# A change to a kernel

A Trainium2 kernel in raw Bass. Each change is traced through the code before it is run; then its result is given, and at the end why.

## The inputs

From the reference program:

~~~python
kernel_name = 'mk_xattn_seq_d2_seqx_r4_2d4f19'
~~~

The reference program's inputs, by name, type and shape:

~~~text
x: float32 [16, 100, 512]
ctx_2048: float32 [16, 361, 512]
mask_Bx1xSxS2_ff0: float32 [16, 1, 100, 361]
mask_BxS2_bf1: bool [16, 361]
L0_xattn_Wq: float32 [512, 512]
L0_xattn_bq: float32 [512]
L0_xattn_Wk: float32 [512, 128]
L0_xattn_bk: float32 [128]
L0_xattn_Wv: float32 [512, 128]
L0_xattn_bv: float32 [128]
L0_xattn_Wo: float32 [512, 512]
L0_xattn_bo: float32 [512]
L0_xattn_gamma: float32 [512]
L0_xattn_beta: float32 [512]
L1_xattn_Wq: float32 [512, 512]
L1_xattn_Wk: float32 [512, 512]
L1_xattn_Wv: float32 [512, 512]
L1_xattn_Wo: float32 [512, 512]
L1_xattn_ln_gamma: float32 [512]
L1_xattn_ln_beta: float32 [512]
L1_xattn_gate: float32 [1]
~~~

## The kernel

This version passes the check below. Parts that the changes do not touch are left out, as marked.

~~~python
from contextlib import ExitStack
import concourse.bass as bass
from concourse import mybir
F32 = mybir.dt.float32
F32R = mybir.dt.float32r
U8 = mybir.dt.uint8
ALU = mybir.AluOpType
ACT = mybir.ActivationFunctionType
P = 128
BIG = 3.0e38
def wait_from(engine, semaphore, count):
    if not isinstance(count, int) or count > 0:
        engine.wait_ge(semaphore, count)
def two_layer_cross_attention(nc, x_rows, x_cols, ctx_rows, ctx_cols, mask0, mask1,
                              wq0, wk0, wv0, wo0, wq1, wk1, wv1, wo1, columns, rows, identity, repeat, out):
    NB, T, D = x_rows.shape
    S = ctx_rows.shape[1]
    C = D // P
    KVH, HD0 = 8, 16
    GR = D // (KVH * HD0)
    HD1 = 32
    SC = 3
    SP = -(-S // SC)
    SE = S + (S & 1)
    SW = 364
    NH = 48
# ... lines 27 to 31 left out
    NPR = 6
# ... lines 33 to 35 left out
    with ExitStack() as ctx:
        def sb(name, shape, dt=F32):
            return ctx.enter_context(nc.sbuf_tensor(name, shape, dt))
        def sem(name):
            return ctx.enter_context(nc.semaphore(name))
        WQ0 = sb("WQ0", [P, C, D])
        WO0 = sb("WO0", [P, C, D])
        WQ1 = sb("WQ1", [P, C, D])
        WO1 = sb("WO1", [P, C, D])
        WK0h, WK0l = sb("WK0h", [P, C, P], F32R), sb("WK0l", [P, C, P], F32R)
        WV0h, WV0l = sb("WV0h", [P, C, P], F32R), sb("WV0l", [P, C, P], F32R)
        WK1h, WK1l = sb("WK1h", [P, C, D], F32R), sb("WK1l", [P, C, D], F32R)
        WV1h, WV1l = sb("WV1h", [P, C, D], F32R), sb("WV1l", [P, C, D], F32R)
        COLS = sb("COLS", [P, GR + 1 + 2 * C])
        BQ0, BK0, G1, B1 = (COLS[:, 0:GR], COLS[:, GR:GR + 1], COLS[:, GR + 1:GR + 1 + C],
                            COLS[:, GR + 1 + C:GR + 1 + 2 * C])
        ROWS = sb("ROWS", [P, P + 3 * D + 1])
        BV0, BO0, G0, B0 = (ROWS[:, 0:P], ROWS[:, P:P + D], ROWS[:, P + D:P + 2 * D], ROWS[:, P + 2 * D:P + 3 * D])
        GT = ROWS[:, P + 3 * D:P + 3 * D + 1]
        ident = sb("ident", [P, P])
        mhalf = sb("mhalf", [P, SC])
        AT = sb("AT", [P, C, SW])
        TH, TL = sb("TH", [P, C, SW], F32R), sb("TL", [P, C, SW], F32R)
# ... lines 59 to 65 stand in the diff
        KHL = sb("KHL", [P, 2, SW], F32R)
        V0T = sb("V0T", [P, SC * SP])
        K0S = sb("K0S", [P, 4, SW], F32R)
        V0P = sb("V0P", [P, SC, KVH, 3 * HD0])
        XT = sb("XT", [P, C, T])
        QHL = sb("QHL", [P, 2, GR, T], F32R)
        Q1S = sb("Q1S", [P, NJ, C, T], F32R)
        RP = sb("RP", [P, 2, P], F32R)
        Q0S = sb("Q0S", [P, 4, GR, T], F32R)
        MK0, MU, MK1 = sb("MK0", [P, S]), sb("MU", [P, S], U8), sb("MK1", [P, S])
        PR = sb("PR", [P, NPR, SW])
        MN, SM = sb("MN", [P, NH]), sb("SM", [P, NH])
# ... lines 78 to 83 left out
        SX = sb("SX", [P, C, P])
        RI = SX[:, :, :].rearrange("p a b -> p (a b)")
        OT = sb("OT", [P, C, T])
# ... lines 87 to 93 stand in the diff
        k1_scr = nc.dram_tensor("k1_scr", (2, 2, P, 2, SW), F32, kind="Internal").ap()
        q_scr = nc.dram_tensor("q_scr", (2, P, GR * T), F32, kind="Internal").ap()
        SCO = ctx.enter_context(nc.psum_tensor("SCO", [P, 3, 512], F32))
        TP = ctx.enter_context(nc.psum_tensor("TP", [P, 2, 512], F32))
        OA = ctx.enter_context(nc.psum_tensor("OA", [P, 512], F32))
        PJ = ctx.enter_context(nc.psum_tensor("PJ", [P, 2, 512], F32))
# ... lines 100 to 102 left out
        l_ct, l_nat, l_xt, l_xn = sem("l_ct"), sem("l_nat"), sem("l_xt"), sem("l_xn")
        l_mk0, l_mk1 = sem("l_mk0"), sem("l_mk1")
        kst, kld, qld = ([sem(f"{n}{par}") for par in range(2)] for n in ("kst", "kld", "qld"))
        k1st, k1ld = ([sem(f"{n}{half}") for half in range(2)] for n in ("k1st", "k1ld"))
        qst, ost, l_id = sem("qst"), sem("ost"), sem("l_id")
        rep_id, rep_mm, rep_act, rep_dve = sem("rep_id"), sem("rep_mm"), sem("rep_act"), sem("rep_dve")
        k0w_h, v0w_h, k1w_h, v1w_h = sem("k0w_h"), sem("v0w_h"), sem("k1w_h"), sem("v1w_h")
        k0w_l, v0w_l, k1w_l, v1w_l, w_q0 = sem("k0w_l"), sem("v0w_l"), sem("k1w_l"), sem("v1w_l"), sem("w_q0")
# ... lines 111 to 119 stand in the diff
        q0_mm, q0_h, q0_l = sem("q0_mm"), sem("q0_h"), sem("q0_l")
        v0_mm, v0_t, v0_tr, v0_ev = sem("v0_mm"), sem("v0_t"), sem("v0_tr"), sem("v0_ev")
        c_st, c_mv, c_ve, c_rs = sem("c_st"), sem("c_mv"), sem("c_ve"), sem("c_rs")
        k1_mm, k1_h, k1_l = sem("k1_mm"), sem("k1_h"), sem("k1_l")
        v1_mm, v1_ev = sem("v1_mm"), sem("v1_ev")
        mk1_a, mk1_b = sem("mk1_a"), sem("mk1_b")
        scored, shifted, prob = sem("scored"), sem("shifted"), sem("prob")
        pt_mm, pt_act, pt_dve = sem("pt_mm"), sem("pt_act"), sem("pt_dve")
        rcp, sums_x = sem("rcp"), sem("sums_x")
        pv, sums_t, inv, attn = sem("pv"), sem("sums_t"), sem("inv"), sem("attn")
        xb, out0_mm, res, y_st, y_mv, y_ve, y_rs = (sem("xb"), sem("out0_mm"), sem("res"), sem("y_st"),
                                                    sem("y_mv"), sem("y_ve"), sem("y_rs"))
        y_n, y_ok, yt_mm, yt_ev = sem("y_n"), sem("y_ok"), sem("yt_mm"), sem("yt_ev")
        q1_mm, q1_h, q1_l, out1_mm, fin = sem("q1_mm"), sem("q1_h"), sem("q1_l"), sem("out1_mm"), sem("fin")
        met_dve, met_pool, met_sp = sem("met_dve"), sem("met_pool"), sem("met_sp")
        def spans(counts):
            ends = {}
            at = 0
            for k in sorted(counts):
# ... lines 139 to 158 stand in the diff
                return pt_dve, DVE_OUTS * b + (p + 3) // 4
# ... lines 160 to 166 left out
        def _(sp):
# ... lines 168 to 198 left out
            def store_keys1(b, m):
                sp.wait_ge(k1_h, 4 * b + m + 1)
                sp.wait_ge(k1_l, 4 * b + m + 1)
                dst = k1_scr[:, m // 2, :, m % 2, :].rearrange("h p s -> p h s")
                sp.dma_start(dst, K1HL[:, m % 2, :, :].bitcast(F32)).then_inc(k1st[m // 2], 16)
            def load_keys1(b, half):
                sp.wait_ge(k1st[half], 32 * b + 32)
                for term in range(4):
                    src = k1_scr[term % 2, half].rearrange("(j d) m f -> d j (m f)", d=HD1)
                    dst = K1S[32 * term:32 * term + 32, :, 2 * half:2 * half + 2, :].bitcast(F32)
                    sp.dma_start(dst.rearrange("d j m s -> d j (m s)"), src).then_inc(k1ld[half], 16)
# ... lines 210 to 233 left out
            sp.wait_ge(wk_c, C)
# ... lines 235 to 241 stand in the diff
                sp.wait_ge(ct_l2, 2 * b + 2)
# ... lines 243 to 245 left out
                sp.dma_start(MU[0:T, :], mask1[b + 1].partition_broadcast(T)).then_inc(l_mk1, 16)
# ... lines 247 to 279 stand in the diff
        @block.tensor
        def _(pe):
            def mm3(dst, wh, wl, xh, xl, start, stop):
                pe.matmul(dst, wh, xh, start=start, stop=False)
                pe.matmul(dst, wl, xh, start=False, stop=False)
                return pe.matmul(dst, wh, xl, start=False, stop=stop)
            def mm3_step(term, dst, wh, wl, xh, xl, start, stop):
                w, x = ((wh, xh), (wl, xh), (wh, xl))[term]
                return pe.matmul(dst, w, x, start=start and term == 0, stop=stop and term == 2)
# ... lines 289 to 313 stand in the diff
                last.then_inc(v0_tr, 1)
# ... lines 315 to 359 left out
            def sums_transposed(b, u):
                dst = OA[:, 2 * T:4 * T] if u < 2 else PJ[:, 1, :]
                pe.wait_ge(sums_x, 3 * b + u + 1)
                for m in range(2 if u < 2 else C):
                    last = pe.transpose(dst[:, m * T:(m + 1) * T], SX[0:T, m, :], ident[0:T, 0:T])
# ... lines 365 to 371 stand in the diff
                    half, c = divmod(i, C)
                    cols = slice(half * (D // 2), (half + 1) * (D // 2))
                    last = pe.matmul(PJ[0:T, 1, cols], OT[:, c, :], WO1[:, c, cols], start=c == 0, stop=c == C - 1)
# ... lines 375 to 379 left out
            def keys1(q, i):
                m, c, term = i // (3 * C), i // 3 % C, i % 3
                cols = slice(m * P, (m + 1) * P)
                last = mm3_step(term, PJ[:, K1_BANK[m], 0:SW], WK1h[:, c, cols], WK1l[:, c, cols], TH[:, c, :],
# ... lines 384 to 399 stand in the diff
            pe.wait_ge(ct_h, 2)
            pe.wait_ge(ct_l2, 2)
            keys0(range(6))
            pe.wait_ge(ct_l, 1)
# ... lines 404 to 417 left out
            last.then_inc(kb_mm, 1)
            pe.wait_ge(wk_g, C)
            for c in range(C):
# ... lines 421 to 452 stand in the diff
                        for G in range(2):
                            pe.wait_ge(kld[G], 32 * b + 32)
                            pe.wait_ge(qld[G], 64 * b + 64)
                        pe.wait_ge(v0_ev, b + 1)
                    for k in (2 * p, 2 * p + 1):
                        if k >= 3 or not first:
                            pe.wait_ge(prob, NH * b + k - 2)
                        score(b, k)
                    if p in PV1_TAIL and not first:
# ... lines 462 to 474 stand in the diff
                        out1(b - 1, range(*OUT1_STEPS[p]))
                    if p >= 2:
                        transpose_probs(b, p - 2)
# ... lines 478 to 518 stand in the diff
                    r = slice(32 * j, 32 * j + 32)
                    for hl in range(2):
                        last = pe.matmul(REP_BANK[j], RP[r, hl, :], QHL[r, hl, :, :].rearrange("p m t -> p (m t)"),
# ... lines 522 to 537 stand in the diff
                        if k >= 35:
# ... lines 539 to 568 stand in the diff
            batch(0, True, True)
            with pe.Fori(1, NB - 1) as b:
# ... lines 571 to 580 left out
        def _(dve):
            def split_ctx(q, c):
                dve.wait_ge(l_ct, 16 * q + 16)
                dve.tensor_copy(TH[:, c, :], AT[:, c, :]).then_inc(ct_h, 1)
# ... lines 585 to 600 stand in the diff
                dve.wait_ge(v0_tr, q + 1)
                dve.tensor_tensor(V0P[0:SP, :, :, HD0:2 * HD0],
                                  bank[0:SP, 0:SC * P].rearrange("p (s h d) -> p s h d", s=SC, h=KVH),
                                  BV0[0:SP, :].rearrange("p (h d) -> p h d", h=KVH).unsqueeze(1)
                                  .to_broadcast([SP, SC, KVH, HD0]), ALU.add)\
                    .then_inc(v0_ev, 1)
            def ctx_stats(q, s):
                if s == 0:
                    dve.wait_ge(l_nat, 32 * q + 32)
                dve.bn_stats(CST[0:SP, s, :], NAT[0:SP, s, :]).then_inc(c_st, 1)
            def ctx_mean(q):
                dve.wait_ge(c_st, 3 * q + 3)
                wait_from(dve, c_ve, q)
                dve.sem_inc(met_dve, 1)
                for s in range(SC):
# ... lines 616 to 623 stand in the diff
            def shift(b, k):
                dve.wait_ge(scored, NH * b + k + 1)
# ... lines 626 to 654 left out
            def unit_outputs(b, u):
# ... lines 656 to 659 left out
                dve.tensor_tensor(dst.rearrange("p c t -> p (c t)"), OA[:, 0:n], RI[:, 0:n], ALU.mult)\
                    .then_inc(attn, 1)
# ... lines 662 to 667 stand in the diff
            dve.memset(V1[:, SC - 1, :], 0.0).then_inc(nat_zero, 1)
            dve.memset(RSB[:, :], 1.0).then_inc(pad_zero, 1)
            dve.memset(ONES[:, :], 1.0).then_inc(pad_zero, 1)
# ... lines 671 to 676 left out
            for c in range(2):
                split_ctx(0, c)
            dve.wait_ge(v0w_h, 1)
# ... lines 680 to 686 stand in the diff
            dve.wait_ge(k0_mm, 1)
            keys0_low(0)
            queries0_low(0)
            dve.wait_ge(kb_mm, 1)
# ... lines 691 to 698 left out
            dve.wait_ge(pool_zero, 3)
# ... lines 700 to 712 stand in the diff
                    if p % 4 == 0 and (p > 0 or not first):
                        if p > 0:
# ... lines 715 to 722 stand in the diff
                        repeat_sums(b - 1, 2)
                    if p == 5 and not first:
# ... lines 725 to 745 stand in the diff
                dve.sem_inc(met_dve, 1)
# ... lines 747 to 751 left out
                dve.wait_ge(y_rs, b + 1)
# ... lines 753 to 763 stand in the diff
                    dve.wait_ge(rep_mm, 4 * b + j + 1)
                    dve.tensor_copy(Q1S[:, j, :, :].rearrange("p m t -> p (m t)"), REP_BANK[j]).then_inc(rep_dve, 1)
                dve.wait_ge(mk1_b, b + 1)
# ... lines 767 to 783 stand in the diff
            batch(NB - 1, False, False)
            probs_out(NB - 1, NPAIR - 3)
            repeat_sums(NB - 1, 2)
            unit_outputs(NB - 1, 2)
            result(NB - 1)
        @block.scalar
# ... lines 790 to 805 stand in the diff
                wait_from(act, pt_mm, NPAIR * b + k // 2 - 2)
                act.activation(PR[0:T, k % NPR, 0:S], SCO[0:T, k % 3, 0:S], ACT.Exp, bias=MN[0:T, k:k + 1],
                               scale=-1.0, accum_out=SM[0:T, k:k + 1]).then_inc(prob, 1)
# ... lines 809 to 822 left out
            def values1(b, s, bank):
                act.wait_ge(v1_mm, 3 * b + s + 1)
                act.activation(V1[0:SP, s, :], bank, ACT.Copy, scale=CRS[0:SP, s:s + 1]).then_inc(v1_ev, 1)
            def keys1_high(b, m, first):
                act.wait_ge(k1_b, 4 * b + m + 1)
                if m >= 2:
                    act.wait_ge(k1st[0], 32 * b + 32)
                elif not first:
                    act.wait_ge(k1st[1], 32 * b)
                act.activation(K1HL[:, m % 2, 0, :], K1F[:, :], ACT.Copy).then_inc(k1_h, 1)
# ... lines 833 to 852 left out
            act.activation(GT, GT, ACT.Tanh).then_inc(gate_t, 1)
            values0_copied(0, SCO[:, 2, :])
            act.wait_ge(l_v1, 16)
# ... lines 856 to 871 stand in the diff
# ... lines 872 to 880 left out
                    if p == 5 and not first:
# ... lines 882 to 922 stand in the diff
            batch(NB - 1, False, False)
            exps(NB - 1, NH - 2)
# ... lines 925 to 929 left out
        def _(pool):
            def split_ctx_low(q):
                pool.wait_ge(ct_h2, q + 1)
                pool.tensor_tensor(TL[:, 2:4, :], AT[:, 2:4, :], TH[:, 2:4, :].bitcast(F32), ALU.subtract)\
                    .then_inc(ct_l, 1)
            def ctx_rstd(q):
                pool.wait_ge(c_mv, 3 * q + 3)
                pool.sem_inc(met_pool, 1)
                pool.tensor_scalar(CVE[0:SP, :], CMV[0:SP, :, 1], EPS1, None, ALU.add).then_inc(c_ve, 1)
                pool.wait_ge(c_ve, q + 1)
# ... lines 940 to 946 stand in the diff
            def keys1_low(b, m):
                pool.wait_ge(k1_f, 4 * b + m + 1)
                pool.tensor_tensor(K1F[:, :], K1F[:, :], KB[:, m:m + 1].to_broadcast([P, SW]), ALU.add)\
                    .then_inc(k1_b, 1)
# ... lines 951 to 959 stand in the diff
            pool.memset(PR[:, :, :], 0.0).then_inc(pool_zero, 1)
# ... lines 961 to 975 stand in the diff
                pool.tensor_scalar(MK1[0:T, :], MU[0:T, :], -1.0, BIG, ALU.add, ALU.mult).then_inc(mk1_a, 1)
# ... lines 977 to 1000 stand in the diff
            batch(NB - 1, False)
def kernel(**inputs):
# ... lines 1003 to 1006 left out
    D, C, KVH, HD, GR = 512, 4, 8, 16, 4
# ... lines 1008 to 1043 left out
~~~

## The check

Each version is built for the chip and then run in the instruction-level simulator with its race detector on. The run must end, and the outputs must be finite and agree with the reference within bounds. A version can fail by a data race, a semaphore race, a deadlock, NaN or inf, wrong values, a read of memory that it has not written, or a refusal by the build. The simulator fills memory that was never written with NaN and refuses most reads of bytes that still belong to an earlier tile.

## Change 1, to the kernel above

~~~diff
--- before.py
+++ after.py
@@ -59,7 +59,8 @@
         CST, CMV, CVE, CRS = sb("CST", [P, SC, 6]), sb("CMV", [P, SC, 2]), sb("CVE", [P, SC]), sb("CRS", [P, SC])
         K1HL = sb("K1HL", [P, 2, 2, SW], F32R)
         K1F = sb("K1F", [P, SW])
-        RSB, KB, VB, ONES = sb("RSB", [P, SW]), sb("KB", [P, C]), sb("VB", [P, D]), sb("ONES", [P, P])
+        RSB, KB, VBC, GB, ONES = (sb("RSB", [P, SW]), sb("KB", [P, C]), sb("VBC", [P, C]), sb("GB", [P, D]),
+                                  sb("ONES", [P, P]))
         K1S = sb("K1S", [P, NJ, C, SW], F32R)
         V1 = sb("V1", [P, SC, D])
         NAT = V1
@@ -87,7 +88,6 @@
         R0, Y = sb("R0", [P, D]), sb("Y", [P, D])
         YST, YMV, YVE, YRS = sb("YST", [P, 6]), sb("YMV", [P, 2]), sb("YVE", [P, 1]), sb("YRS", [P, 1])
         YT = OT
-        BREP = Y[:, :].rearrange("p (c n) -> p c n", c=C)
         WK1_raw = PT_flat[:, 0:C * D].rearrange("p (c n) -> p c n", c=C)
         WV1_raw = PT_flat[:, WV1_AT:WV1_AT + C * D].rearrange("p (c n) -> p c n", c=C)
         k_scr = nc.dram_tensor("k_scr", (2, 2, P // 2, SW), F32, kind="Internal").ap()
@@ -111,9 +111,10 @@
         gate_t, w_q0b, pad_zero, nat_zero = sem("gate_t"), sem("w_q0b"), sem("pad_zero"), sem("nat_zero")
         wk_g, wk_cm, wk_c, wv_g, wv_cm, wv_c = (sem("wk_g"), sem("wk_cm"), sem("wk_c"), sem("wv_g"), sem("wv_cm"),
                                                 sem("wv_c"))
-        kb_mm, kb_ev, brep, vb_mm, vb_ev = sem("kb_mm"), sem("kb_ev"), sem("brep"), sem("vb_mm"), sem("vb_ev")
-        dg, rs_mm, rs_ev, k1_f, k1_b, v1_b = (sem("dg"), sem("rs_mm"), sem("rs_ev"), sem("k1_f"),
-                                              sem("k1_b"), sem("v1_b"))
+        kb_mm, kb_ev, vb_ev, vb_rep, gb_mm, gb_ev = (sem("kb_mm"), sem("kb_ev"), sem("vb_ev"), sem("vb_rep"),
+                                                     sem("gb_mm"), sem("gb_ev"))
+        dg, rs_mm, rs_ev, k1_f, k1_b, y_b = (sem("dg"), sem("rs_mm"), sem("rs_ev"), sem("k1_f"),
+                                              sem("k1_b"), sem("y_b"))
         pool_zero = sem("pool_zero")
         ct_h, ct_h2, ct_l, ct_l2, th_free = sem("ct_h"), sem("ct_h2"), sem("ct_l"), sem("ct_l2"), sem("th_free")
         k0_mm, k0_h, k0_l = sem("k0_mm"), sem("k0_h"), sem("k0_l")
@@ -139,20 +140,17 @@
                 ends[k] = (at, at + counts[k])
                 at += counts[k]
             return ends
-        K1_EARLY = spans({22: 3, 23: 4})
+        K1_CHAIN = 2 * 3 * C - 12
+        K1_EARLY = spans({17: 4, 18: 4, 19: 4, 20: 3, 21: 3, 22: 3, 23: 3})
+        K1_EARLY = {p: (i + K1_CHAIN, j + K1_CHAIN) for p, (i, j) in K1_EARLY.items()}
         K1_AHEAD = K1_EARLY[23][1]
-        K1_LATE = spans({0: 3, 1: 2, 2: 2, 3: 1, 4: 1, 5: 4, 6: 2, 7: 2, 9: 2, 10: 3, 11: 2, 12: 3, 13: 4, 14: 4,
-                         15: 2, 16: 4})
+        K1_LATE = spans({1: 3, 2: 6, 5: 3})
         K1_STEPS = {p: (i + K1_AHEAD, j + K1_AHEAD) for p, (i, j) in K1_LATE.items()}
-        Q0_STEPS = {16: (0, 6), 17: (6, 16)}
-        K0_STEPS = {16: (0, 6), 18: (6, 12)}
-        V0_STEPS = {20: (0, 6), 21: (6, 12)}
-        OUT1_STEPS = {6: (0, 2), 7: (2, 4), 8: (4, 6), 9: (6, 8)}
-        PV0_PARTS = {8: (0, 0, 2), 10: (0, 2, 3), 11: (1, 0, 2), 12: (1, 2, 3), 15: (2, 0, 2)}
+        V1_STEPS = spans({8: 2, 9: 4, 10: 6, 11: 4, 12: 5, 13: 6, 14: 5, 15: 4})
+        OUT1_STEPS = {6: (0, 3), 7: (3, 5), 8: (5, 8)}
+        PV0_PARTS = {7: (0, 0, 2), 9: (0, 2, 3), 11: (1, 0, 2), 12: (1, 2, 3), 15: (2, 0, 2)}
         PV1_TAIL = {0: (4, 2, 4), 1: (4, 4, 6), 3: (5, 0, 3), 4: (5, 3, 6)}
-        K1_BANK = (0, 0, 0, 1)
-        K1_SCALED = {2: 0, 8: 1, 14: 2}
-        K1_SPLIT = {3: 0, 9: 1, 15: 2}
+        K1_BANK = (0, 1, 0, 0)
         REP_BANK = (SCO[:, 2, 0:C * T], TP[:, 0, 0:C * T], TP[:, 1, 0:C * T], SCO[:, 0, 0:C * T])
         def copied_out(b, p):
             if p % 4 == 1:
@@ -235,7 +233,11 @@
             sp.dma_start(WQ1[:, :, :], wq1).then_inc(l_o, 16)
             sp.wait_ge(wv_c, C)
             sp.dma_start(WO1[:, :, :], wo1).then_inc(l_o, 16)
+            store_keys1(0, 0)
+            store_keys1(0, 1)
             def batch(b, first):
+                wait_from(sp, scored, NH * b - 8)
+                load_keys1(b, 0)
                 sp.wait_ge(q0_mm, b + 1)
                 sp.dma_start(XT[:, :, :], x_cols[b + 1]).then_inc(l_xt, 16)
                 sp.wait_ge(ct_l, b + 1)
@@ -247,33 +249,31 @@
                 wait_from(sp, pv, NHALF * b)
                 sp.wait_ge(c_st, 3 * b + 3)
                 load_ctx_rows(b + 1)
-                store_keys1(b, 0)
-                store_keys1(b, 1)
-                load_keys1(b, 0)
+                store_keys1(b, 2)
+                store_keys1(b, 3)
+                load_keys1(b, 1)
                 if not first:
                     sp.wait_ge(fin, b)
                     sp.dma_start(out[b - 1], R0[0:T, :]).then_inc(ost, 16)
                     sp.wait_ge(ost, 16 * b)
                     sp.dma_start(R0[0:T, :], x_rows[b]).then_inc(l_xn, 16)
-                store_keys1(b, 2)
-                store_keys1(b, 3)
-                load_keys1(b, 1)
                 sp.wait_ge(shifted, NH * b + 32)
                 sp.dma_start(MK0[0:T, :], mask0[b + 1]).then_inc(l_mk0, 16)
                 spread_heads0(b + 1)
+                store_keys1(b + 1, 0)
+                store_keys1(b + 1, 1)
             batch(0, True)
             with sp.Fori(1, NB - 1) as b:
                 batch(b, False)
-            store_keys1(NB - 1, 0)
-            store_keys1(NB - 1, 1)
+            sp.wait_ge(scored, NH * (NB - 1) - 8)
             load_keys1(NB - 1, 0)
+            store_keys1(NB - 1, 2)
+            store_keys1(NB - 1, 3)
+            load_keys1(NB - 1, 1)
             sp.wait_ge(fin, NB - 1)
             sp.dma_start(out[NB - 2], R0[0:T, :]).then_inc(ost, 16)
             sp.wait_ge(ost, 16 * (NB - 1))
             sp.dma_start(R0[0:T, :], x_rows[NB - 1]).then_inc(l_xn, 16)
-            store_keys1(NB - 1, 2)
-            store_keys1(NB - 1, 3)
-            load_keys1(NB - 1, 1)
             sp.wait_ge(fin, NB)
             sp.dma_start(out[NB - 1], R0[0:T, :]).then_inc(ost, 16)
             sp.wait_ge(ost, 16 * NB)
@@ -289,25 +289,25 @@
             def keys0(steps=range(3 * C)):
                 for i in steps:
                     c, term = divmod(i, 3)
-                    last = mm3_step(term, PJ[:, 1, 0:SW], WK0h[:, c, :], WK0l[:, c, :], TH[:, c, :], TL[:, c, :],
+                    last = mm3_step(term, PJ[:, 0, 0:SW], WK0h[:, c, :], WK0l[:, c, :], TH[:, c, :], TL[:, c, :],
                                     c == 0, c == C - 1)
                     if i == 3 * C - 1:
                         last.then_inc(k0_mm, 1)
             def queries0(steps=range(GR * C)):
                 for i in steps:
                     g, c = divmod(i, C)
-                    last = pe.matmul(PJ[:, 0, g * T:(g + 1) * T], WQ0[:, c, g * P:(g + 1) * P],
+                    last = pe.matmul(PJ[:, 1, g * T:(g + 1) * T], WQ0[:, c, g * P:(g + 1) * P],
                                      XT[:, c, :], start=c == 0, stop=c == C - 1)
                     if i == GR * C - 1:
                         last.then_inc(q0_mm, 1)
-            def values0(bank=PJ[:, 0, :], steps=range(3 * C)):
+            def values0(bank=PJ[:, 1, :], steps=range(3 * C)):
                 for i in steps:
                     c, term = divmod(i, 3)
                     last = mm3_step(term, bank[:, 0:SW], WV0h[:, c, :], WV0l[:, c, :], TH[:, c, :], TL[:, c, :],
                                     c == 0, c == C - 1)
                     if i == 3 * C - 1:
                         last.then_inc(v0_mm, 1)
-            def values0_transposed(q, bank=PJ[:, 0, :]):
+            def values0_transposed(q, bank=PJ[:, 1, :]):
                 pe.wait_ge(v0_t, q + 1)
                 for c in range(SC):
                     last = pe.transpose(bank[0:SP, c * P:(c + 1) * P], V0T[:, c * SP:(c + 1) * SP], ident[:, :])
@@ -365,7 +365,7 @@
                 last.then_inc(sums_t, 1)
             def out0(b):
                 for c in range(C):
-                    last = pe.matmul(PJ[0:T, 1, :], OT[:, c, :], WO0[:, c, :], start=c == 0, stop=c == C - 1)
+                    last = pe.matmul(SCO[0:T, 2, :], OT[:, c, :], WO0[:, c, :], start=c == 0, stop=c == C - 1)
                 last.then_inc(out0_mm, 1)
             def out1(b, steps):
                 for i in steps:
@@ -384,16 +384,16 @@
                                 TL[:, c, :], c == 0, c == C - 1)
                 if i % (3 * C) == 3 * C - 1:
                     last.then_inc(k1_mm, 1)
-            V1_BANK = (PJ[0:SP, 0, :], SCO[0:SP, 0, :], SCO[0:SP, 1, :])
+            V1_BANK = (PJ[0:SP, 0, :], PJ[0:SP, 1, :], PJ[0:SP, 0, :])
             def values1(b, steps):
                 for i in steps:
-                    s, c = divmod(i, C)
+                    s, c, term = i // (3 * C), i // 3 % C, i % 3
                     rows = slice(s * SP, (s + 1) * SP)
-                    last = mm3(V1_BANK[s], TH[:, c, rows], TL[:, c, rows], WV1h[:, c, :], WV1l[:, c, :],
-                               c == 0, c == C - 1)
-                    if c == C - 1:
+                    last = mm3_step(term, V1_BANK[s], TH[:, c, rows], TL[:, c, rows], WV1h[:, c, :], WV1l[:, c, :],
+                                    c == 0, c == C - 1)
+                    if i % (3 * C) == 3 * C - 1:
                         last.then_inc(v1_mm, 1)
-                    elif s == SC - 1:
+                    elif s == SC - 1 and term == 2:
                         last.then_inc(th_free, 1)
             pe.wait_ge(pad_zero, 1)
             pe.wait_ge(k0w_l, 1)
@@ -421,32 +421,47 @@
                 last = pe.matmul(SCO[:, 0, :], ONES[:, :], WQ1[:, c, :], start=c == 0, stop=c == C - 1)
             last.then_inc(wk_cm, 1)
             pe.wait_ge(l_v1, 16)
-            pe.wait_ge(brep, 1)
-            for c in range(C):
-                last = pe.matmul(TP[:, 0, :], BREP[:, c, :], WV1_raw[:, c, :], start=c == 0, stop=c == C - 1)
-            last.then_inc(vb_mm, 1)
+            for m in range(C):
+                for c in range(C):
+                    last = pe.matmul(TP[:, 0, m:m + 1], WV1_raw[:, c, m * P:(m + 1) * P], B1[:, c:c + 1],
+                                     start=c == 0, stop=c == C - 1)
+            last.then_inc(kb_mm, 1)
             pe.wait_ge(wv_g, C)
             for c in range(C):
                 last = pe.matmul(SCO[:, 1, :], ONES[:, :], WO1[:, c, :], start=c == 0, stop=c == C - 1)
             last.then_inc(wv_cm, 1)
             pe.wait_ge(k1w_l, 1)
-            pe.wait_ge(q0_l, 4)
             for i in range(K1_AHEAD):
+                if i == 0:
+                    pe.wait_ge(k0_l, 1)
+                elif i == 3 * C:
+                    pe.wait_ge(q0_l, 4)
+                elif i == 6 * C:
+                    pe.wait_ge(k1_f, 1)
                 keys1(0, i)
             pe.wait_ge(wv_c, C)
             pe.wait_ge(kb_ev, 1)
             pe.wait_ge(vb_ev, 1)
             pe.wait_ge(rs_ev, 1)
-            def keys1_steps(b, first, p):
+            def keys1_steps(b, p):
                 for i in range(*K1_STEPS.get(p, (0, 0))):
-                    if i in (3 * C, 6 * C):
-                        pe.wait_ge(k1_f, 4 * b + i // (3 * C))
-                    elif i == 9 * C:
+                    if i == 9 * C:
+                        pe.wait_ge(k1_f, 4 * b + 3)
+                    keys1(b, i)
+            def values1_steps(b, first, p):
+                for i in range(*V1_STEPS.get(p, (0, 0))):
+                    if i == 0:
+                        pe.wait_ge(k1_f, 4 * b + 4)
                         if first:
-                            pe.wait_ge(k0_l, 1)
+                            pe.wait_ge(v1w_l, 1)
+                    elif i == 3 * C:
+                        if first:
+                            pe.wait_ge(k1_f, 2)
                         else:
                             pe.wait_ge(fin, b)
-                    keys1(b, i)
+                    elif i == 6 * C:
+                        pe.wait_ge(v1_ev, 3 * b + 1)
+                    values1(b, (i,))
             def batch(b, first, more):
                 for p in range(L0P):
                     if p == 0:
@@ -462,13 +477,15 @@
                         h, i, j = PV1_TAIL[p]
                         out_half(b - 1, h, range(i, j))
                         if p == 4:
+                            pe.wait_ge(k1_f, 4 * b + 2)
                             sums_transposed(b - 1, 2)
                     if p in PV0_PARTS:
                         h, i, j = PV0_PARTS[p]
                         out_half(b, h, range(i, j))
                         if p == 12:
                             sums_transposed(b, 0)
-                    keys1_steps(b, first, p)
+                    keys1_steps(b, p)
+                    values1_steps(b, first, p)
                     if p in OUT1_STEPS and not first:
                         if p == 6:
                             pe.wait_ge(attn, 3 * b)
@@ -478,41 +495,49 @@
                     elif not first:
                         transpose_probs(b - 1, NPAIR - 2 + p)
                 out_half(b, 2, range(2, 3))
-                keys1_steps(b, first, 16)
+                if more:
+                    pe.wait_ge(l_xt, 16 * b + 32)
+                    pe.wait_ge(v1_ev, 3 * b + 2)
+                    queries0(range(4))
                 transpose_probs(b, 14)
-                pe.wait_ge(k1_f, 4 * b + 3)
-                if first:
-                    pe.wait_ge(v1w_l, 1)
-                values1(b, range(2))
+                if more:
+                    queries0(range(4, 10))
                 transpose_probs(b, 15)
-                values1(b, range(2, 3))
+                if more:
+                    queries0(range(10, 16))
                 out_half(b, 3, range(3))
                 sums_transposed(b, 1)
-                values1(b, range(3, 4))
-                pe.wait_ge(k1_f, 4 * b + 4)
+                if more:
+                    pe.wait_ge(v1_ev, 3 * b + 3)
+                    pe.wait_ge(ct_l2, 2 * b + 4)
+                    keys0(range(6))
                 pe.wait_ge(attn, 3 * b + 2)
                 if first:
                     pe.wait_ge(l_o, 160)
                     pe.wait_ge(rep_id, 1)
                 out0(b)
-                pe.wait_ge(prob, NH * b + 31)
-                values1(b, range(4, 8))
-                pe.wait_ge(prob, NH * b + 32)
-                values1(b, range(8, 9))
+                if more:
+                    pe.wait_ge(ct_h2, b + 2)
+                    pe.wait_ge(ct_l, b + 2)
+                    keys0(range(6, 12))
+                    pe.wait_ge(q0_l, 4 * b + 8)
+                    values0(steps=range(8))
                 pe.wait_ge(y_ok, b + 1)
                 for c in range(C):
-                    last = pe.transpose(PJ[:, 1, c * T:(c + 1) * T], Y[0:T, c * P:(c + 1) * P], ident[0:T, 0:T])
+                    last = pe.transpose(SCO[:, 0, c * T:(c + 1) * T], Y[0:T, c * P:(c + 1) * P], ident[0:T, 0:T])
                 last.then_inc(yt_mm, 1)
-                values1(b, range(9, 10))
-                pe.wait_ge(v1_ev, 3 * b + 1)
+                if more:
+                    values0(steps=range(8, 12))
                 pe.wait_ge(yt_ev, b + 1)
                 for m in range(C):
                     for c in range(C):
-                        last = pe.matmul(PJ[:, 0, m * T:(m + 1) * T], WQ1[:, c, m * P:(m + 1) * P], YT[:, c, :],
+                        last = pe.matmul(SCO[:, 1, m * T:(m + 1) * T], WQ1[:, c, m * P:(m + 1) * P], YT[:, c, :],
                                          start=c == 0, stop=c == C - 1)
                 last.then_inc(q1_mm, 1)
-                values1(b, range(10, 12))
-                pe.wait_ge(v1_ev, 3 * b + 2)
+                if more:
+                    pe.wait_ge(k0_l, b + 2)
+                    for i in range(K1_CHAIN):
+                        keys1(b + 1, i)
                 pe.wait_ge(q1_h, b + 1)
                 pe.wait_ge(q1_l, b + 1)
                 for j in range(NJ):
@@ -522,16 +547,12 @@
                                          start=hl == 0, stop=hl == 1)
                     last.then_inc(rep_mm, 1)
                 if more:
-                    pe.wait_ge(l_xt, 16 * b + 32)
+                    values0_transposed(b + 1)
                 for p in range(L0P, NPAIR):
                     if p == 16:
-                        if more:
-                            queries0(range(*Q0_STEPS[p]))
                         pe.wait_ge(rep_act, 2 * b + 2)
                         pe.wait_ge(rep_dve, 2 * b + 2)
                         pe.wait_ge(k1ld[0], 64 * b + 64)
-                    elif p == 17:
-                        pe.wait_ge(v1_ev, 3 * b + 3)
                     elif p == 20:
                         pe.wait_ge(k1ld[1], 64 * b + 64)
                     for k in (2 * p, 2 * p + 1):
@@ -539,30 +560,25 @@
                             pe.wait_ge(prob, NH * b + k - 2)
                         score(b, k)
                     if p == 23:
-                        pe.wait_ge(v1_b, 3 * b + 3)
                         if more:
                             pe.wait_ge(rs_ev, b + 2)
+                        if first:
+                            pe.wait_ge(gb_ev, 1)
                         out_half(b, 4, range(2))
-                    if more and p in Q0_STEPS and p > 16:
-                        queries0(range(*Q0_STEPS[p]))
-                    if more and p in K0_STEPS:
-                        if p == 16:
-                            pe.wait_ge(ct_l2, 2 * b + 4)
-                        else:
-                            pe.wait_ge(ct_h2, b + 2)
-                            pe.wait_ge(ct_l, b + 2)
-                        keys0(range(*K0_STEPS[p]))
-                    if more and p == 19:
+                    if more and p == 17:
                         rstd_rows(b + 1)
-                    if more and p in V0_STEPS:
-                        if p == 20:
-                            pe.wait_ge(q0_l, 4 * b + 8)
-                        values0(steps=range(*V0_STEPS[p]))
+                    if first and p == 20:
+                        pe.wait_ge(vb_rep, 1)
+                        pe.wait_ge(rs_ev, 2)
+                        for c in range(C):
+                            last = pe.matmul(OA[:, :], SX[:, c, :], WO1[:, c, :], start=c == 0, stop=c == C - 1)
+                        last.then_inc(gb_mm, 1)
                     if more and p in K1_EARLY:
-                        if p == 22:
-                            pe.wait_ge(k0_l, b + 2)
-                            values0_transposed(b + 1, PJ[:, 1, :])
                         for i in range(*K1_EARLY[p]):
+                            if i == 3 * C:
+                                pe.wait_ge(v0_ev, b + 2)
+                            elif i == 6 * C:
+                                pe.wait_ge(k1_f, 4 * b + 5)
                             keys1(b + 1, i)
                     if p >= 18:
                         transpose_probs(b, p - 2)
@@ -585,16 +601,17 @@
                 dve.wait_ge(ct_h, 2 * q + c + 1)
                 dve.tensor_tensor(TL[:, c, :], AT[:, c, :], TH[:, c, :].bitcast(F32), ALU.subtract).then_inc(ct_l2, 1)
             def split_ctx_high(q):
+                dve.wait_ge(l_ct, 16 * q + 16)
                 dve.tensor_copy(TH[:, 2:4, :], AT[:, 2:4, :]).then_inc(ct_h2, 1)
             def keys0_low(q):
                 dve.wait_ge(k0_h, q + 1)
-                dve.scalar_tensor_tensor(out=KHL[:, 1, :], in0=PJ[:, 1, 0:SW], scalar=BK0[:, 0:1],
+                dve.scalar_tensor_tensor(out=KHL[:, 1, :], in0=PJ[:, 0, 0:SW], scalar=BK0[:, 0:1],
                                          in1=KHL[:, 0, :].bitcast(F32), op0=ALU.add, op1=ALU.subtract)\
                     .then_inc(k0_l, 1)
             def queries0_low(q):
                 for g in range(GR):
                     dve.wait_ge(q0_h, 4 * q + 4)
-                    dve.scalar_tensor_tensor(out=QHL[:, 1, g, :], in0=PJ[:, 0, g * T:(g + 1) * T],
+                    dve.scalar_tensor_tensor(out=QHL[:, 1, g, :], in0=PJ[:, 1, g * T:(g + 1) * T],
                                              scalar=BQ0[:, g:g + 1], in1=QHL[:, 0, g, :].bitcast(F32),
                                              op0=ALU.add, op1=ALU.subtract).then_inc(q0_l, 1)
             def values0(q, bank=PJ[:, 1, :]):
@@ -616,8 +633,7 @@
                     dve.bn_aggr(CMV[0:SP, s, :], CST[0:SP, s, :]).then_inc(c_mv, 1)
             def keys1_scaled(b, m):
                 dve.wait_ge(k1_mm, 4 * b + m + 1)
-                if m >= 1 or not isinstance(b, int) or b > 0:
-                    dve.wait_ge(k1_l, 4 * b + m)
+                wait_from(dve, k1_l, 4 * b + m)
                 if m == 0:
                     dve.wait_ge(rs_ev, b + 1)
                 dve.tensor_tensor(K1F[:, :], PJ[:, K1_BANK[m], 0:SW], RSB[:, :], ALU.mult).then_inc(k1_f, 1)
@@ -662,6 +678,7 @@
             def result(b):
                 dve.wait_ge(gate_t, 1)
                 dve.wait_ge(out1_mm, b + 1)
+                dve.wait_ge(y_b, b + 1)
                 dve.scalar_tensor_tensor(out=R0[0:T, :], in0=PJ[0:T, 1, :], scalar=GT[0:T, 0:1], in1=Y[0:T, :],
                                          op0=ALU.mult, op1=ALU.add).then_inc(fin, 1)
             dve.memset(AT[:, :, S:SW], 0.0).then_inc(pad_zero, 1)
@@ -680,7 +697,6 @@
             dve.tensor_tensor(flat(WV0l), V1_flat[:, C * P:2 * C * P], flat(WV0h).bitcast(F32), ALU.subtract)\
                 .then_inc(v0w_l, 1)
             dve.wait_ge(l_sm, 16)
-            dve.tensor_copy(BREP, B1.unsqueeze(2).to_broadcast([P, C, P])).then_inc(brep, 1)
             for s in range(SC):
                 ctx_stats(0, s)
             ctx_mean(0)
@@ -700,13 +716,15 @@
             dve.wait_ge(l_row, 16)
             values0(0, SCO[:, 2, :])
             dve.wait_ge(wv_cm, 1)
-            dve.wait_ge(vb_mm, 1)
+            dve.wait_ge(kb_mm, 2)
             for c in range(C):
                 dve.scalar_tensor_tensor(out=WV1_raw[:, c, :], in0=SCO[:, 1, :], scalar=-1.0 / D,
                                          in1=WO1[:, c, :], op0=ALU.mult, op1=ALU.add)\
                     .then_inc(wv_c, 1)
             dve.wait_ge(l_rp, 16)
             dve.tensor_copy(RP[:, :, :], SX[:, 0:2, :]).then_inc(rep_id, 1)
+            keys1_scaled(0, 0)
+            keys1_scaled(0, 1)
             def batch(b, first, more):
                 dve.wait_ge(l_mk0, 16 * b + 16)
                 for p in range(L0P):
@@ -715,8 +733,10 @@
                             probs_out(b, p - 3)
                         else:
                             probs_out(b - 1, NPAIR - 3)
-                    if p in K1_SCALED:
-                        keys1_scaled(b, K1_SCALED[p])
+                    if p == 0:
+                        keys1_scaled(b, 2)
+                    elif p == 6:
+                        keys1_scaled(b, 3)
                     for k in (2 * p, 2 * p + 1):
                         shift(b, k)
                     if p == 1 and not first:
@@ -725,21 +745,32 @@
                         unit_outputs(b - 1, 2)
                     if p == 9:
                         repeat_sums(b, 0)
-                    if p == 10 and not first:
+                    if p == 9 and not first:
                         result(b - 1)
                     if p == 13:
                         unit_outputs(b, 0)
-                    if more and p in (11, 12, 13):
-                        ctx_stats(b + 1, p - 11)
-                    if more and p == 14:
+                    if more and p == 9:
+                        ctx_stats(b + 1, 0)
+                    if more and p == 10:
+                        ctx_stats(b + 1, 1)
+                        ctx_stats(b + 1, 2)
+                    if more and p == 11:
                         ctx_mean(b + 1)
                 probs_out(b, 13)
+                if more:
+                    dve.wait_ge(v1_mm, 3 * b + 3)
+                    split_ctx_high(b + 1)
                 repeat_sums(b, 1)
-                keys1_scaled(b, 3)
+                if more:
+                    for c in range(2):
+                        dve.wait_ge(th_free, 3 * b + c + 1)
+                        split_ctx(b + 1, c)
                 unit_outputs(b, 1)
+                if more:
+                    queries0_low(b + 1)
                 dve.wait_ge(out0_mm, b + 1)
                 dve.wait_ge(xb, b + 1)
-                dve.tensor_tensor(R0[0:T, :], PJ[0:T, 1, :], R0[0:T, :], ALU.add).then_inc(res, 1)
+                dve.tensor_tensor(R0[0:T, :], SCO[0:T, 2, :], R0[0:T, :], ALU.add).then_inc(res, 1)
                 dve.wait_ge(res, b + 1)
                 dve.bn_stats(YST[0:T, :], R0[0:T, :]).then_inc(y_st, 1)
                 dve.wait_ge(y_st, b + 1)
@@ -753,11 +784,9 @@
                 dve.scalar_tensor_tensor(out=Y[0:T, :], in0=Y[0:T, :], scalar=YRS[0:T, 0:1], in1=B0[0:T, :],
                                          op0=ALU.mult, op1=ALU.add).then_inc(y_ok, 1)
                 if more:
-                    for c in range(2):
-                        dve.wait_ge(th_free, 3 * b + c + 1)
-                        split_ctx(b + 1, c)
+                    keys0_low(b + 1)
                 dve.wait_ge(q1_h, b + 1)
-                dve.tensor_tensor(QHL[:, 1, :, :].rearrange("p m t -> p (m t)"), PJ[:, 0, 0:C * T],
+                dve.tensor_tensor(QHL[:, 1, :, :].rearrange("p m t -> p (m t)"), SCO[:, 1, 0:C * T],
                                   QHL[:, 0, :, :].bitcast(F32).rearrange("p m t -> p (m t)"), ALU.subtract)\
                     .then_inc(q1_l, 1)
                 for j in (1, 3):
@@ -767,17 +796,18 @@
                 for p in range(L0P, NPAIR):
                     if p == 20:
                         probs_out(b, 17)
+                    if more and p == 19:
+                        keys1_scaled(b + 1, 0)
+                    elif more and p == 21:
+                        keys1_scaled(b + 1, 1)
                     for k in (2 * p, 2 * p + 1):
                         shift(b, k)
-                        if k == 32 and more:
-                            dve.wait_ge(v1_mm, 3 * b + 3)
-                            split_ctx_high(b + 1)
-                    if more and p == 18:
-                        queries0_low(b + 1)
-                    if more and p == 19:
-                        keys0_low(b + 1)
-                    if more and p == 22:
+                    if more and p == 16:
                         values0(b + 1)
+                    if first and p == 18:
+                        dve.wait_ge(vb_ev, 1)
+                        dve.wait_ge(inv, 2)
+                        dve.tensor_copy(SX[:, :, :], VBC[:, :].unsqueeze(2).to_broadcast([P, C, P])).then_inc(vb_rep, 1)
             batch(0, True, True)
             with dve.Fori(1, NB - 1) as b:
                 batch(b, False, True)
@@ -790,16 +820,16 @@
         def _(act):
             def keys0_high(q):
                 act.wait_ge(k0_mm, q + 1)
-                act.activation(KHL[:, 0, :], PJ[:, 1, 0:SW], ACT.Identity, bias=BK0[:, 0:1]).then_inc(k0_h, 1)
-            def values0_copied(q, bank=PJ[:, 0, :]):
+                act.activation(KHL[:, 0, :], PJ[:, 0, 0:SW], ACT.Identity, bias=BK0[:, 0:1]).then_inc(k0_h, 1)
+            def values0_copied(q, bank=PJ[:, 1, :]):
                 act.wait_ge(v0_mm, q + 1)
                 wait_from(act, v0_tr, q)
                 act.activation(V0T[:, :], bank[:, 0:SC * SP], ACT.Copy).then_inc(v0_t, 1)
             def queries0_high(q):
                 act.wait_ge(q0_mm, q + 1)
-                wait_from(act, rep_mm, 4 * q)
+                wait_from(act, rep_mm, 4 * q - 4)
                 for g in range(GR):
-                    act.activation(QHL[:, 0, g, :], PJ[:, 0, g * T:(g + 1) * T], ACT.Identity,
+                    act.activation(QHL[:, 0, g, :], PJ[:, 1, g * T:(g + 1) * T], ACT.Identity,
                                    bias=BQ0[:, g:g + 1]).then_inc(q0_h, 1)
             def exps(b, k):
                 act.wait_ge(shifted, NH * b + k + 1)
@@ -856,16 +886,17 @@
             for c in range(C):
                 act.activation(WO1[:, c, :], WV1_raw[:, c, :], ACT.Copy, scale=G1[:, c:c + 1])\
                     .then_inc(wv_g, 1)
-            act.wait_ge(kb_mm, 1)
+            act.wait_ge(kb_mm, 2)
             act.activation(KB[:, :], TP[:, 1, 0:C], ACT.Copy).then_inc(kb_ev, 1)
+            act.activation(VBC[:, :], TP[:, 0, 0:C], ACT.Copy).then_inc(vb_ev, 1)
             act.wait_ge(wk_c, C)
             act.activation(flat(WK1h), PT_flat[:, 0:C * D], ACT.Copy).then_inc(k1w_h, 1)
             act.wait_ge(pad_zero, 3)
             rstd_out(0)
-            act.wait_ge(vb_mm, 1)
-            act.activation(VB[:, :], TP[:, 0, :], ACT.Copy).then_inc(vb_ev, 1)
             act.wait_ge(wv_c, C)
             act.activation(flat(WV1h), PT_flat[:, WV1_AT:WV1_AT + C * D], ACT.Copy).then_inc(v1w_h, 1)
+            keys1_high(0, 0, True)
+            keys1_high(0, 1, True)
             def batch(b, first, more):
                 for p in range(L0P + 1):
                     if p > 0:
@@ -882,41 +913,51 @@
                         unit_sums(b - 1, 2, C * T)
                     if p == 13:
                         unit_sums(b, 0, 2 * T)
-                    if p in K1_SPLIT:
-                        keys1_high(b, K1_SPLIT[p], first)
+                    if p == 2:
+                        keys1_high(b, 2, first)
+                    elif p == 7:
+                        keys1_high(b, 3, first)
+                    elif p == 11:
+                        if more:
+                            act.wait_ge(c_st, 3 * b + 6)
+                        values1(b, 0, PJ[0:SP, 0, :])
+                    elif p == 14:
+                        values1(b, 1, PJ[0:SP, 1, :])
                 probs_out(b, 14)
+                values1(b, 2, PJ[0:SP, 0, :])
                 probs_out(b, 15)
                 if more:
-                    act.wait_ge(c_st, 3 * b + 6)
-                values1(b, 0, PJ[0:SP, 0, :])
+                    queries0_high(b + 1)
                 unit_sums(b, 1, 2 * T)
-                keys1_high(b, 3, first)
-                values1(b, 1, SCO[0:SP, 0, :])
+                if more:
+                    keys0_high(b + 1)
                 act.wait_ge(yt_mm, b + 1)
-                act.activation(YT[:, :, :].rearrange("p c t -> p (c t)"), PJ[:, 1, 0:C * T], ACT.Copy)\
+                act.activation(YT[:, :, :].rearrange("p c t -> p (c t)"), SCO[:, 0, 0:C * T], ACT.Copy)\
                     .then_inc(yt_ev, 1)
+                if more:
+                    values0_copied(b + 1)
                 act.wait_ge(q1_mm, b + 1)
-                act.wait_ge(qst, 16 * b + 16)
-                act.activation(QHL[:, 0, :, :].rearrange("p m t -> p (m t)"), PJ[:, 0, 0:C * T], ACT.Copy)\
+                act.wait_ge(qst, 16 * b + (32 if more else 16))
+                act.activation(QHL[:, 0, :, :].rearrange("p m t -> p (m t)"), SCO[:, 1, 0:C * T], ACT.Copy)\
                     .then_inc(q1_h, 1)
                 for j in (0, 2):
                     act.wait_ge(rep_mm, 4 * b + j + 1)
                     act.activation(Q1S[:, j, :, :].rearrange("p m t -> p (m t)"), REP_BANK[j], ACT.Copy)\
                         .then_inc(rep_act, 1)
-                values1(b, 2, SCO[0:SP, 1, :])
                 for p in range(L0P + 1, NPAIR):
                     exps(b, 2 * p - 2)
                     exps(b, 2 * p - 1)
                     if p >= 19 and p != 20:
                         probs_out(b, p - 3)
                     if more and p == 18:
-                        queries0_high(b + 1)
-                    if more and p == 19:
-                        keys0_high(b + 1)
-                    if more and p == 20:
                         rstd_out(b + 1)
-                    if more and p == 22:
-                        values0_copied(b + 1)
+                    elif more and p == 21:
+                        keys1_high(b + 1, 0, False)
+                    elif more and p == 22:
+                        keys1_high(b + 1, 1, False)
+                    if first and p == 21:
+                        act.wait_ge(gb_mm, 1)
+                        act.activation(GB[:, :], OA[:, :], ACT.Copy, scale=GT[:, 0:1]).then_inc(gb_ev, 1)
             batch(0, True, True)
             with act.Fori(1, NB - 1) as b:
                 batch(b, False, True)
@@ -940,7 +981,7 @@
                 pool.tensor_tensor(CRS[0:SP, :], CVE[0:SP, :], mhalf[0:SP, :], ALU.pow).then_inc(c_rs, 1)
             def rstd_diagonal(q):
                 pool.wait_ge(c_rs, q + 1)
-                wait_from(pool, v0_tr, q)
+                pool.wait_ge(v0_tr, q + 1)
                 pool.tensor_tensor(DG[0:SP, :].rearrange("p (s n) -> p s n", s=SC),
                                    ident[0:SP, 0:SP].unsqueeze(1).to_broadcast([SP, SC, SP]),
                                    CRS[0:SP, :].unsqueeze(2).to_broadcast([SP, SC, SP]), ALU.mult).then_inc(dg, 1)
@@ -951,9 +992,6 @@
                 pool.wait_ge(k1_h, 4 * b + m + 1)
                 pool.tensor_tensor(K1HL[:, m % 2, 1, :], K1F[:, :], K1HL[:, m % 2, 0, :].bitcast(F32),
                                    ALU.subtract).then_inc(k1_l, 1)
-            def values1_shifted(b, s):
-                pool.wait_ge(v1_ev, 3 * b + s + 1)
-                pool.tensor_tensor(V1[0:SP, s, :], V1[0:SP, s, :], VB[0:SP, :], ALU.add).then_inc(v1_b, 1)
             pool.memset(V0P[:, :, :, :], 0.0).then_inc(pool_zero, 1)
             pool.memset(mhalf[:, :], -0.5).then_inc(pool_zero, 1)
             split_ctx_low(0)
@@ -961,15 +999,16 @@
             pool.wait_ge(pool_zero, 3)
             ctx_rstd(0)
             pool.wait_ge(l_id, 16)
-            pool.wait_ge(v0_tr, 1)
             rstd_diagonal(0)
             pool.wait_ge(kb_ev, 1)
             pool.wait_ge(l_row, 16)
             pool.wait_ge(v1w_h, 1)
             pool.tensor_tensor(flat(WV1l), PT_flat[:, WV1_AT:WV1_AT + C * D], flat(WV1h).bitcast(F32), ALU.subtract)\
                 .then_inc(v1w_l, 1)
+            keys1_low(0, 0)
+            keys1_low(0, 1)
             def batch(b, more):
-                keys1_low(b, 0)
+                keys1_low(b, 2)
                 pool.wait_ge(l_mk1, 16 * b + 16)
                 wait_from(pool, shifted, NH * b)
                 pool.sem_inc(met_pool, 1)
@@ -977,24 +1016,25 @@
                 pool.wait_ge(mk1_a, b + 1)
                 pool.sem_inc(met_pool, 1)
                 pool.tensor_scalar(MK1[0:T, :], MK1[0:T, :], BIG, None, ALU.mult).then_inc(mk1_b, 1)
-                keys1_low(b, 1)
-                keys1_low(b, 2)
+                keys1_low(b, 3)
                 pool.wait_ge(l_xn, 16 * b + 16)
                 pool.tensor_tensor(R0[0:T, :], R0[0:T, :], BO0[0:T, :], ALU.add).then_inc(xb, 1)
-                keys1_low(b, 3)
+                if more:
+                    split_ctx_low(b + 1)
+                    pool.wait_ge(v1_ev, 3 * b + 3)
+                    ctx_rstd(b + 1)
                 pool.wait_ge(y_mv, b + 1)
                 pool.sem_inc(met_pool, 1)
                 pool.tensor_scalar(YVE[0:T, :], YMV[0:T, 1:2], EPS0, None, ALU.add).then_inc(y_ve, 1)
                 pool.wait_ge(y_ve, b + 1)
                 pool.tensor_tensor(YRS[0:T, :], YVE[0:T, :], mhalf[0:T, 0:1], ALU.pow).then_inc(y_rs, 1)
-                values1_shifted(b, 0)
-                values1_shifted(b, 1)
-                if more:
-                    split_ctx_low(b + 1)
-                    pool.wait_ge(v1_ev, 3 * b + 3)
-                    ctx_rstd(b + 1)
+                if more:
                     rstd_diagonal(b + 1)
-                values1_shifted(b, 2)
+                    keys1_low(b + 1, 0)
+                    keys1_low(b + 1, 1)
+                pool.wait_ge(yt_mm, b + 1)
+                pool.wait_ge(gb_ev, 1)
+                pool.tensor_tensor(Y[0:T, :], Y[0:T, :], GB[0:T, :], ALU.add).then_inc(y_b, 1)
             batch(0, True)
             with pool.Fori(1, NB - 1) as b:
                 batch(b, True)
~~~

### Trace

1. Hunks in order.
- Buffers: VB [P,D] goes; VBC [P,C] and GB [P,D] come; BREP (an alias of Y) goes.
- Semaphores: brep, vb_mm and v1_b go; vb_rep, gb_mm, gb_ev and y_b come; kb_mm now counts to 2.
- Tables: K1_EARLY, K1_LATE, V1_STEPS, OUT1_STEPS, PV0_PARTS and K1_BANK change.
- SP: stores of keys m 0,1 and the load of half 0 move one batch ahead.
- PE: keys0 to PJ 0; queries0 and values0 to PJ 1; out0 to SCO 2; Y transposes to SCO 0; q1 to SCO 1; values1 to PJ 0,1,0; new gb matmul in OA.
- DVE, ACT, Pool: matching banks and places; Pool adds GB to Y instead of VB to V1.

2. Value algebra. Before, `V1 + VB`; now `Y + GB`, with GB = tanh gate × (VB @ WO1). Normalised probabilities sum to 1, so the constant row passes through attention. VBC column m holds VB[m*128..], made by `WV1_raw[:, c, m*P:(m+1)*P]` against `B1[:, c:c+1]`. SX[:, c, :] repeats it over 128 columns as lhsT, so every row of OA is VB @ WO1. That assumes OT's chunk order is V1's column order, as `WO1[:, c, cols]` against OT[:, c] suggests. The result adds `PJ*GT + Y`. The algebra holds.

3. Prologue banks. Each TP[:,0,m] group ends before the next `start`, so clearing the bank's bits harms no open sum. `kb_mm` reaches 2 from PE alone. ACT waits for 2 before reading both TP banks, and DVE waits for 2 before rewriting WV1_raw. PE waits `vb_ev, 1` before the first batch. B1 is now read straight by PE; its load wait falls in omitted lines that also serve the key bias.

4. Steps of keys1. K1_CHAIN = 24-12 = 12, so m=0 is 0..12. Early: p17 12..16, p18 16..20, p19 20..24 (m=1, bank 1), p20..23 24..36 (m=2, bank 0). K1_AHEAD=36. Late: p1 36..39, p2 39..45, p5 45..48 (m=3, bank 0). No step is lost. V1_STEPS: p8 0..2, p9 ..6, p10 ..12, p11 ..16, p12 ..21, p13 ..27, p14 ..32, p15 ..36. All 36 are covered.

5. PJ bank 0 over a middle batch b:
- m=2, then m=3 after `k1_f >= 4b+3`.
- values1 s=0 after 4b+4.
- s=2 at i=24 after `v1_ev 3b+1`.
- keys0(b+1) after 3b+3.
- keys1(b+1) m=0 after `k0_l b+2`.
- m=2 after `k1_f 4b+5`.
Each overwrite has its reader's wait.

6. PJ bank 1:
- m=1, then sums_transposed(b-1,2) after `k1_f 4b+2`.
- out1 after `attn 3b`.
- values1 s=1 after `fin b` (or `k1_f 2` when first).
- queries0 after `v1_ev 3b+2`.
- values0 after `q0_l 4b+8`, then its transposes after v0_t.
- m=1 after `v0_ev b+2`.
In the last batch, no PE wait names `v1_ev 3b+2` or `3b+3` before the final sums. Is that a race? ACT is strict FIFO, and PE waits later prob values that follow ACT's read. It is ordered.

7. SCO. The removed `prob` waits at 31 and 32 guarded banks 0 and 1. Now out0 uses bank 2 (k=29), the Y transposes bank 0 (k=30), q1 bank 1 (k=31). transpose_probs(b,15) must first have the probabilities of k=30 and 31; its body is left out, but without that wait the passing kernel would read PR early. REP j=0 in bank 2 follows y_ok, which follows the DVE read of out0. j=3 in bank 0 follows yt_ev. Score k=34 in bank 1 follows q1_h and q1_l.

8. QHL now takes queries0(b+1) before q1(b). queries0_high waits `rep_mm 4q-4` = 4b, so rep of b-1 is done; q=1 gives 0, with no earlier rep. ACT's q1 write waits `qst 16b+32`, so the q0 store has read QHL. DVE's low half follows q1_h.

9. Can that wait deadlock? SP reaches spread_heads0(b+1) after fin b, stores m=2,3 (ACT p2 and p7) and shifted 48b+32. It needs q0_l and k0_l. DVE issues keys0_low before waiting q1_h, and ACT's keys0_high comes before yt. PE's keys0 finishes before y_ok. The chain advances. The last batch waits 16b+16, matching NB stores.

10. Keys by SP. load_keys1(b,0) waits `scored 48b-8` = 48(b-1)+40, so half-0 scores k 32..39 are complete. Half 1 follows pv NHALF*b. The store of (b+1,0) into k1_scr half 0 follows k1_h from ACT at p21, after PE waited k1ld[0] 64b+64 at p16. K1HL reuse: m>=2 waits k1st[0] 32b+32; m<2 of b+1 waits k1st[1] 32(b+1), already issued.

11. K1F at p19 and p21: DVE m=0 waits rs_ev b+2 (ACT p18). m=1 waits k1_l 4b+5, which needs ACT keys1_high at p21; its exps 40,41 need only DVE p20. Pool is past rstd_diagonal. PE p20 waits k1_f 4b+5 from DVE p19. No cycle appears. In the prologue, PE step 24 waits k1_f 1 after wv_cm and rs_mm work is issued.

12. Context. Pool's DG follows v0_tr b+2. TH/TL: split_ctx_high waits v1_mm 3b+3; split_ctx c=0,1 waits th_free 3b+c+1, raised on term 2 only, three per batch. V1 over NAT: values1(b,0) waits c_st 3b+6, with stats at p9 and p10. CRS rewrite waits v1_ev 3b+3.

13. GB path. DVE p18 writes SX after vb_ev and `inv 2`; its own attn read of RI is complete by then, since PE waits `attn 3b+2` before out0 and DVE waits out0_mm. PE p20 waits vb_rep and rs_ev 2, so OA is free of the rstd rows. ACT p21 reads OA; PE p23 waits gb_ev before out_half(4). WO1 is final by `l_o 160`. repeat_sums(0,2) rewrites SX in batch 1, after scores that complete behind gb_mm; the Trainium skill says matmuls complete in program order.

14. GT is ACT's own earlier output, now used as `scale` without a gate_t wait. The Trainium skill's ScalarE warning concerns a scale operand read right behind its writer with no semaphore. Here ACT's later v0_t increment is waited by PE, and ACT then waits on PE results, so the write is complete.

15. Y: Pool adds after yt_mm b+1 and gb_ev; DVE result waits y_b b+1, and the next Y write follows it through `fin`, which PE waits for before values1 s=1, and the later scores that DVE waits for. Pool in batch 0 blocks on gb_ev only after keys1_low(1,0) and (1,1), which ACT p21 needs first. The SBUF tensors' sizes grow by 16 bytes a partition.

16. Nothing found breaks an order. The riskiest access is the SX/OA reuse for GB, closed by `pe.wait_ge(rs_ev, 2)`, `vb_rep` and `pe.wait_ge(gb_ev, 1)`; the GT read and unseen helper lines leave residual doubt. The forecast is a pass.

Verdict before the run: it passes the check (chance of passing: 77 in 100).

### Result

The version passed the check. It also gave the right result on a Trainium2 chip.

## Why change 1 passed

A near version failed with a data race:

~~~text
RaceCondition: Single-core race (core 0)
READ(AT) without proper synchronization with prior op WRITE(AT) that updates l_ct to 32, but this READ only waited on l_ct >= 16. The prior op is SDMA packets on HWDGE queue of SP (qSPDynamicHW) engines 0,1,2,3,4,5,6,7,8,9,10,11,12,13,14,15 (#48 on engine 0).
Prior Instruction I-120 :  SP DMACopy wait:S[ct_l2]>=2 out=[dt.float32@AT_set:[[1456, 128], [364, 4], [1, 361]]] in=[dt.float32@ctx_cols_set+184832:[[361, 512], [1, 1], [1, 361]]] queue=qSPDynamicHW mode=Copy oob_is_err=True cce_op=AluOpType.bypass single_packet=False ant_dge_precooked=False  update:S[l_ct]+=16
[cut]
~~~

From that version to this one:

~~~diff
--- before.py
+++ after.py
@@ -602,4 +602,5 @@
                 dve.tensor_tensor(TL[:, c, :], AT[:, c, :], TH[:, c, :].bitcast(F32), ALU.subtract).then_inc(ct_l2, 1)
             def split_ctx_high(q):
+                dve.wait_ge(l_ct, 16 * q + 16)
                 dve.tensor_copy(TH[:, 2:4, :], AT[:, 2:4, :]).then_inc(ct_h2, 1)
             def keys0_low(q):
~~~

The change turns round the order of the context splits on the vector queue. In the passing kernel `split_ctx(b + 1, c)` ran after the Y block and `split_ctx_high(b + 1)` only at `k == 32`. The former's `dve.wait_ge(l_ct, 16 * q + 16)` therefore covered the latter's read of AT. Now `split_ctx_high(b + 1)` stands first, after `probs_out(b, 13)`, behind only `dve.wait_ge(v1_mm, 3 * b + 3)`. That count frees TH; it does not say that the new AT has landed. The added `dve.wait_ge(l_ct, 16 * q + 16)` says so: for q = 1 it asks for 32.

The near version lacks exactly this line. Its message names the SP DMACopy that writes AT from the context columns, waits `S[ct_l2]>=2` (the load of batch 1's columns, issued in batch b = 0) and brings l_ct to 32, against a read that had waited only for 16. The reader's id is cut; it is likely the `TH[:, 2:4, :]` copy of `split_ctx_high(1)`. The rule comes from the message, and the DMA page agrees: data has landed only once the full increment has arrived. A chip run of the near version: not run.

The other moves hold through their own waits, such as `k1_f`, `v1_ev` and `fin` on the two PJ banks.

The trace in hindsight. The forecast was right, but the deciding place was passed over. Step 12 took up this very call with "split_ctx_high waits v1_mm 3b+3" and never asked about AT or named l_ct, although the diff adds that wait. Step 16 ranked the SX/OA reuse as riskiest; the near run shows the AT read as a real one.

Two small points in the trace are false. Step 1 says that the load of half 0 moves one batch ahead: only the stores of m 0,1 go to the batch before, while `load_keys1(b, 0)` goes to the head of its own batch. Step 15 says that ACT p21 needs both keys1_low(1,0) and (1,1): p21 calls only `keys1_high(b + 1, 0, False)`, and m = 1 comes at p22, behind the write of gb_ev, so the order still holds. The table spans (12..36, 36..48, 0..36), 48b-8 = 48(b-1)+40, three th_free per batch and 16 bytes of growth in the tensors' sizes recount correctly.

Step 7 rests on the left-out body of `transpose_probs`, step 3 on left-out load waits, step 2 on an assumed chunk order. The result settles the chunk order and the GT doubt of step 14 for these runs; the checker found no race in the left-out parts.

To carry over. When two reads of one DMA-filled buffer change places on an engine's queue, check that the read now first carries its own wait for that load's full count. A wait that frees the destination need not cover the source.
